# A change to a kernel

A Trainium2 kernel in raw Bass. Each change is traced through the code before it is run; then its result is given, and at the end why.

## The inputs

From the reference program:

~~~python
kernel_name = 'mk_metaformer_d1_conv_nchw512_r2_c18b30'
~~~

The reference program's inputs, by name, type and shape:

~~~text
x: float32 [8, 256, 32, 32]
L0_conv_qkv_w: float32 [768, 256, 1, 1]
L0_conv_agg_dw_w: float32 [768, 1, 5, 5]
L0_conv_agg_pw_w: float32 [768, 8, 1, 1]
L0_conv_proj_w: float32 [256, 512, 1, 1]
L0_conv_bn_gamma: float32 [256]
L0_conv_bn_beta: float32 [256]
L0_conv_bn_mean: float32 [256]
L0_conv_bn_var: float32 [256]
L0_ffn_router_w: float32 [11, 256]
L0_ffn_W1: float32 [6, 256, 341]
L0_ffn_b1: float32 [6, 341]
L0_ffn_W2: float32 [6, 341, 256]
L0_ffn_b2: float32 [6, 256]
~~~

## The kernel

This version passes the check below. Parts that the changes do not touch are left out, as marked.

~~~python
import numpy as np
from contextlib import ExitStack
import concourse.bass as bass
from concourse import mybir
F32 = mybir.dt.float32
F16 = mybir.dt.float16
U32 = mybir.dt.uint32
ALU = mybir.AluOpType
ACT = mybir.ActivationFunctionType
AX_X = mybir.AxisListType.X
P = 128
B, C, HH, WW = 8, 256, 32, 32
T = HH * WW
CT = C // P
QKV = 3 * C
QT = QKV // P
DIM = 8
TAPS = 5
E, F = 6, 341
FT = (E * F + P - 1) // P
NP_ = 11
CH = 512
NCH = T // CH
TT = T // P
HG = P // DIM
RD = P + HG
WB = 2
GB = 4
LAG = 3
X_SCALE, W_SCALE, G_SCALE = 256.0, 64.0, 16.0
LN_C_EPS, LN_T_EPS, ATT_EPS, BN_EPS = 1e-6, 1e-5, 1e-15, 1e-5
CENTER = (TAPS // 2) * TAPS + TAPS // 2
LAST_TAP = CENTER + 1
BASE_TAPS = [CENTER + TAPS, CENTER - TAPS, CENTER - 1, CENTER + 2 * TAPS, CENTER - 2 * TAPS, CENTER - 2,
             CENTER + TAPS + 1, CENTER - TAPS - 1]
def base_taps(first, m):
    return (0 if m < 2 else len(BASE_TAPS)) if first else 3
def tap_order(first, pair):
    skip = BASE_TAPS[:base_taps(first, 2 * pair)] + [CENTER, LAST_TAP]
    return [CENTER] + [t for t in range(TAPS * TAPS) if t not in skip] + [LAST_TAP, None]
def tap_ops(first, pair):
    return sum(2 * len(tap_order(first, p)) for p in range(pair))
def schedule(a, d, c, f):
    o = []
    features = iter(range(NCH * FT if f else 0))
    def second(n):
        o.append(("second", n))
        if n % FT == FT - 1:
            o.append(("final", n // FT))
    def ffn(k):
        for _ in range(k):
            n = next(features, None)
            if n is not None:
                o.append(("ffn", n))
                if n > 0:
                    o.append(("gsplit", n - 1))
                if n >= LAG:
                    second(n - LAG)
    def with_base(items):
        for item in items:
            o.append(item)
            o.extend(waiting[:at_a_time])
            del waiting[:at_a_time]
    def qkv(m):
        with_base(("qkv", m, ch) for ch in range(NCH))
    def agg(*ms):
        o.extend(("agg", m, ch) for m in ms for ch in range(NCH))
    first = d and not c
    waiting = [("base", 1, m, i) for m in range(2, QT) for i in range(base_taps(first, m))] if d else []
    at_a_time = 6 if first else 1
    def spread_out(items, every):
        for n, item in enumerate(items):
            o.append(item)
            if n % every == every - 1:
                ffn(1)
    if d:
        qkv(4)
        qkv(5)
    if a:
        o.extend([("squares", 0), ("sums", 0)])
    if a and not d:
        o.append(("weights", 0))
    if c:
        agg(4, 5)
        ffn(1)
        with_base([("kv", 1, 0), ("kv", 1, 1)])
        o.append(("mask", 1))
    if a:
        o.append(("stats", 0, 0))
    ffn(1)
    if a:
        o.extend([("stats", 0, 1), ("rnorm", 0)])
    if c:
        spread_out([("att", 1, t) for t in range(TT)], 2)
        o.append(("scale", 1))
    ffn(2)
    if a:
        o.extend([("rbc", 0, ch) for ch in range(NCH)] + [("apply", 0)])
    if a and not d:
        o.append(("weights", 1))
    if c:
        o.extend(("back", 1, ch, g) for ch in range(NCH) for g in range(2))
    ffn(1)
    if a:
        o.extend([("high", 0), ("low", 0)])
    if c:
        with_base(("proj", ch, m) for ch in range(NCH) for m in range(CT))
    ffn(1)
    if d:
        o.append(("relu_q",))
        spread_out([("tok", t) for t in range(2)], 2)
    if c:
        o.extend([("squares", 1), ("sums", 1)])
    if d:
        spread_out([("tok", t) for t in range(2, TT)], 2)
        with_base([("kv", 0, 0), ("kv", 0, 1)])
        o.append(("mask", 0))
    if c:
        o.extend([("stats", 1, 0), ("rnorm", 1)])
    ffn(1)
    if d:
        spread_out([("att", 0, t) for t in range(TT)], 2)
        o.append(("scale", 0))
    if c:
        o.extend([("rbc", 1, ch) for ch in range(NCH)] + [("apply", 1)])
    ffn(2)
    if d:
        o.extend(("back", 0, ch, g) for ch in range(NCH) for g in range(2))
    if c:
        o.extend([("high", 1), ("usum",), ("low", 1)])
    if a:
        qkv(0)
        qkv(1)
    if c:
        o.append(("logits",))
    ffn(1)
    o.extend(waiting)
    if d:
        agg(0, 1)
    waiting = [("base", 0, m, i) for m in range(2) for i in range(base_taps(not d, m))] if a else []
    ffn(2)
    if a:
        qkv(2)
    if d:
        with_base(("agg", m, ch) for m in (2, 3) for ch in range(NCH))
    o.extend(waiting)
    ffn(2)
    if c:
        o.append(("exp",))
    ffn(NCH * FT)
    if f:
        o.append(("gsplit", NCH * FT - 1))
        second(NCH * FT - LAG)
    for ch in range(NCH):
        if a:
            o.append(("qkv", 3, ch))
        if f:
            second(NCH * FT - LAG + 1 + ch)
    return o
BANKED = ("qkv", "agg", "kv", "stats", "rbc", "att", "back", "proj", "tok", "logits", "ffn")
def fills(order):
    return {it: n for n, it in enumerate([it for it in order if it[0] in BANKED])}
def past(s, k):
    return not isinstance(s, int) or s >= k
def build(nc, x, w_qkv, w_dw, w_pw, w_proj, bn, bn_rows, w_router, w1, b1, w2, b2, parts, out):
    with ExitStack() as ctx:
        def sb(name, shape, dt=F32):
            return ctx.enter_context(nc.sbuf_tensor(name, shape, dt))
        def sem(name):
            return ctx.enter_context(nc.semaphore(name))
        wqh, wql = (sb(n, [P, CT, QKV], F16) for n in ("wqh", "wql"))
        w1h, w1l = (sb(n, [P, CT, FT * P], F16) for n in ("w1h", "w1l"))
        w2h, w2l = (sb(n, [P, FT, C], F16) for n in ("w2h", "w2l"))
        wp = sb("wp", [P, 2 * CT, C])
        pw = sb("pw", [P, QT, P])
        dww = sb("dww", [P, QT, TAPS * TAPS])
        b1s = sb("b1s", [P, FT])
        b2s = sb("b2s", [P, CT, E])
        rws = sb("rws", [P, CT, NP_])
        pws = sb("pws", [P, FT + E, NP_])
        bnc = sb("bnc", [P, 4, CT])
        ident = sb("ident", [P, P])
        blk = sb("blk", [P, P])
        hm = sb("hm", [P, HG])
        mean_w = sb("mean_w", [P, P])
        spread = sb("spread", [P, P])
        iota11 = sb("iota11", [P, NP_])
        pbias = sb("pbias", [P, CT])
        xa = sb("xa", [P, CT, T])
        nrm = sb("nrm", [P, CT, T])
        xh, xl = (sb(n, [P, CT, T], F16) for n in ("xh", "xl"))
        yrs = [sb(f"yr{i}", [P, CT, T]) for i in range(2)]
        ths, tls = ([sb(f"{n}{i}", [P, CT, T], F16) for i in range(2)] for n in ("th", "tl"))
        rb = sb("rb", [P, T])
        qkvs = sb("qkvs", [P, QT, T])
        dwo = sb("dwo", [P, QT, T])
        qr = sb("qr", [P, 2, T])
        kt = sb("kt", [P, TT, 2, P])
        vt = sb("vt", [P, TT, 2, P + 2])
        ac = sb("ac", [P, 2, T])
        kvr = sb("kvr", [P, 2, P + 1])
        kvm = sb("kvm", [P, 2, RD])
        tapb = sb("tapb", [P, 2, T])
        den = sb("den", [P, TT, 2, HG])
        sum_b = sb("sum_b", [P, 2, CH])
        hb = sb("hb", [P, GB, CH])
        gh, gl = (sb(n, [P, GB, CH], F16) for n in ("gh", "gl"))
        st = [sb(f"st{i}", [P, 2, TT]) for i in range(2)]
        sv = [sb(f"sv{i}", [P, 4, TT]) for i in range(2)]
        mhalf = sb("mhalf", [P, TT])
        us = sb("us", [P, CT])
        lg = sb("lg", [P, 16])
        mx = sb("mx", [P, 8])
        ix = sb("ix", [P, 8], U32)
        rt = sb("rt", [P, 16])
        ex = sb("ex", [P, 16])
        wsel = sb("wsel", [P, 2, NP_])
        ewt = sb("ewt", [P, FT + E, NP_])
        ewr = sb("ewr", [P, FT + E])
        ews = [sb(f"ew{i}", [P, FT + E]) for i in range(2)]
        obt = sb("obt", [P, CT, E])
        ewg = [sb(f"ewg{i}", [P, FT + E]) for i in range(2)]
        obs = [sb(f"ob{i}", [P, CT]) for i in range(2)]
        w1r = dwo[:, 0:4, :].rearrange("p (k a) n -> p k (a n)", k=CT)
        wqr = dwo[:, 4:6, :].rearrange("p a n -> p (a n)")[:, 0:CT * QKV].rearrange("p (k n) -> p k n", k=CT)
        w2r = [yr[:].rearrange("p a (t n) -> p (a t) n", n=C) for yr in yrs]
        bnr = qr[:, :, 0:C]
        dacc = ctx.enter_context(nc.psum_tensor("dacc", [P, 2, T], F32))
        acc = ctx.enter_context(nc.psum_tensor("acc", [P, CT, CH], F32))
        wbk = [ctx.enter_context(nc.psum_tensor(f"wbk{i}", [P, CH], F32)) for i in range(WB)]
        wq_loaded = sem("wq_loaded")
        w1_loaded = sem("w1_loaded")
        bn_loaded = sem("bn_loaded")
        w_loaded = sem("w_loaded")
        x_loaded = sem("x_loaded")
        yr_loaded = sem("yr_loaded")
        w2_loaded = sem("w2_loaded")
        out_stored = sem("out_stored")
        mean_made = sem("mean_made")
        consts_made = sem("consts_made")
        setup_pool = sem("setup_pool")
        q_means = sem("q_means")
        w1_means = sem("w1_means")
        q_centred = sem("q_centred")
        w1_centred = sem("w1_centred")
        q_high = sem("q_high")
        w_high = sem("w_high")
        q_split = sem("q_split")
        weights_ready = sem("weights_ready")
        bn_root = sem("bn_root")
        setup_dve = sem("setup_dve")
        bank_filled = sem("bank_filled")
        bank_drained = sem("bank_drained")
        squared = [sem(f"squared{i}") for i in range(2)]
        summed = [sem(f"summed{i}") for i in range(2)]
        ln_chain = [sem(f"ln_chain{i}") for i in range(2)]
        diag_made = [sem(f"diag_made{i}") for i in range(2)]
        normed = [sem(f"normed{i}") for i in range(2)]
        high_made = [sem(f"high_made{i}") for i in range(2)]
        low_made = [sem(f"low_made{i}") for i in range(2)]
        taps = sem("taps")
        tap_scaled = sem("tap_scaled")
        tap_added = sem("tap_added")
        kvm_made = [sem(f"kvm_made{i}") for i in range(2)]
        rden_made = [sem(f"rden_made{i}") for i in range(2)]
        att_scaled = [sem(f"att_scaled{i}") for i in range(2)]
        q_relued = sem("q_relued")
        y_made = sem("y_made")
        u_made = sem("u_made")
        max_made = sem("max_made")
        exp_made = sem("exp_made")
        route = sem("route")
        g_high = sem("g_high")
        g_scaled = sem("g_scaled")
        g_low = sem("g_low")
        summed_up = sem("summed_up")
        acc_drained = sem("acc_drained")
        out_made = sem("out_made")
        ew_chain = sem("ew_chain")
        pool_gate = sem("pool_gate")
        dve_gate = sem("dve_gate")
        SEED = 4
        NB = CT * NCH
        ROUTE = 13
        block = ctx.enter_context(nc.Block())
        KINDS = [(1, 0, 0, 0), (1, 1, 0, 0), (1, 1, 1, 0), (1, 1, 1, 1), (0, 1, 1, 1), (0, 0, 1, 1), (0, 0, 0, 1)]
        FULL = KINDS[3]
        ORD = {k: schedule(*k) for k in KINDS}
        FIL = {k: fills(o) for k, o in ORD.items()}
        NF = {k: len(f) for k, f in FIL.items()}
        assert all(n % WB == 0 for n in NF.values()) and B % 2 == 0
        def tail(it):
            return min(NF[k] - (FIL[k][it] + 1) for k in KINDS[:4])
        def is_first(j):
            return isinstance(j, int) and j == 0
        def taps_done(j, pair):
            if is_first(j):
                return tap_ops(True, pair)
            return j * tap_ops(False, QT // 2) + (tap_ops(True, QT // 2) - tap_ops(False, QT // 2)
                                                  + tap_ops(False, pair))
        def base_done(j, m):
            def before(first, m):
                return sum(base_taps(first, i) for i in range(m))
            if is_first(j):
                return before(True, m)
            return j * before(False, QT) + (before(True, QT) - before(False, QT) + before(False, m))
        def drained_qkv(kind, base, d, m):
            if d == 1 and m < 4:
                return base - tail(("qkv", m, NCH - 1))
            return base + (FIL[kind]["qkv", m, NCH - 1] + 1)
        def clip(tap):
            dy, dx = tap // TAPS - TAPS // 2, tap % TAPS - TAPS // 2
            oy, iy, ny = max(0, -dy), max(0, dy), HH - abs(dy)
            ox, ix, nx = max(0, -dx), max(0, dx), WW - abs(dx)
            return (slice(oy, oy + ny), slice(ox, ox + nx)), (slice(iy, iy + ny), slice(ix, ix + nx))
        def run_steps(eng, step):
            base = 0
            for s in range(3):
                step(KINDS[s], s, s % 2, base)
                base += NF[KINDS[s]]
            pairs = (B - 4) // 2
            with eng.Fori(0, pairs) as it:
                step(FULL, it * 2 + 3, 1, it * (2 * NF[FULL]) + base)
                step(FULL, it * 2 + 4, 0, it * (2 * NF[FULL]) + (base + NF[FULL]))
            base += 2 * pairs * NF[FULL]
            for s in range(3 + 2 * pairs, B + 3):
                kind = KINDS[max(3, 4 + s - B)]
                step(kind, s, s % 2, base)
                base += NF[kind]
        @block.sync
        def _(sp):
            sp.dma_start(wqr, w_qkv.rearrange("(k p) n -> p k n", p=P)).then_inc(wq_loaded, 16)
            sp.dma_start(xa[:], x[0].rearrange("(k p) n -> p k n", p=P)).then_inc(x_loaded, 16)
            sp.dma_start(w1r, w1.rearrange("(k p) n -> p k n", p=P)).then_inc(w1_loaded, 16)
            sp.dma_start(rws[:], w_router.rearrange("(k p) n -> p k n", p=P)).then_inc(w1_loaded, 16)
            sp.dma_start(bnc[:], bn).then_inc(bn_loaded, 16)
            for i in range(2):
                sp.dma_start(bnr[:, i, :], bn_rows[i:i + 1, :].to_broadcast([P, C])).then_inc(bn_loaded, 16)
            sp.dma_start(wp[:], w_proj.rearrange("(k p) n -> p k n", p=P)).then_inc(bn_loaded, 16)
            for i in range(2):
                sp.dma_start(w2r[i], w2.rearrange("(i t p) n -> i p t n", p=P, i=2)[i]).then_inc(w2_loaded, 16)
            sp.dma_start(dww[:], w_dw.rearrange("(k p) n -> p k n", p=P)).then_inc(w_loaded, 16)
            for g in range(HG):
                sp.dma_start(pw[g * DIM:(g + 1) * DIM, :, :], w_pw.rearrange("i (m n) -> i m n", m=QT)
                             ).then_inc(w_loaded, 16)
            sp.dma_start(b2s[:], b2.rearrange("(k p) n -> p k n", p=P)).then_inc(w_loaded, 16)
            sp.dma_start(b1s[:], b1).then_inc(w_loaded, 16)
            sp.dma_start(pws[:], parts.rearrange("p (t n) -> p t n", n=NP_)).then_inc(w_loaded, 16)
            sp.wait_ge(weights_ready, 1)
            for i in range(2):
                sp.dma_start(yrs[i][:], x[i].rearrange("(k p) n -> p k n", p=P)).then_inc(yr_loaded, 16)
            def step(kind, s, par, base):
                if kind[0] and (not isinstance(s, int) or s < B - 1):
                    sp.wait_ge(normed[0], s * 2 + 2)
                    sp.dma_start(xa[:], x[bass.ds(s + 1, 1)].rearrange("o (k p) n -> p (o k) n", p=P)
                                 ).then_inc(x_loaded, 16)
                if kind[3]:
                    jf = s - 3
                    yr = yrs[1 - par]
                    for c in range(NCH):
                        sp.wait_ge(out_made, jf * NB + (SEED + (c + 1) * CT))
                        sp.dma_start(out[bass.ds(jf, 1), :, c * CH:(c + 1) * CH].rearrange("o (k p) n -> p (o k) n", p=P),
                                     yr[:, :, c * CH:(c + 1) * CH]).then_inc(out_stored, 16)
                    if not isinstance(s, int) or s <= B:
                        sp.wait_ge(out_stored, jf * (16 * NCH) + 16 * NCH)
                        sp.dma_start(yr[:], x[bass.ds(s - 1, 1)].rearrange("o (k p) n -> p (o k) n", p=P)
                                     ).then_inc(yr_loaded, 16)
# ... lines 368 to 370 left out
        def _(pe):
# ... lines 372 to 388 left out
            def step(kind, s, par, base):
# ... lines 390 to 394 left out
                for it in ORD[kind]:
# ... lines 396 to 479 left out
                    elif what == "logits":
                        pe.wait_ge(u_made, j * 2 + 2)
                        for k in range(CT):
                            last = nc.tensor.matmul(b[:, 0:NP_], us[:, k:k + 1].to_broadcast([P, P]), rws[:, k, :],
                                                    start=(k == 0), stop=(k == CT - 1))
                    elif what == "ffn":
                        f = it[1]
                        c, t = f // FT, f % FT
# ... lines 488 to 491 left out
            def split_product(dst, wh, wl, dh, dl, m, c):
                parts = [(w, d, k) for w, d in ((wh, dh), (wh, dl), (wl, dh)) for k in range(CT)]
                for i, (w, d, k) in enumerate(parts):
                    last = nc.tensor.matmul(dst, w[:, k, m * P:(m + 1) * P], d[:, k, c * CH:(c + 1) * CH],
                                            start=(i == 0), stop=(i == len(parts) - 1))
                return last
            def second(kind, jf, base, f):
                c, t = f // FT, f % FT
                pe.wait_ge(g_low, jf * (NCH * FT) + (f + 1))
                if t == 0:
                    pe.wait_ge(acc_drained, jf * NB + (SEED + c * CT))
                for m in range(CT):
                    for i, (w, d) in enumerate(((w2h, gh), (w2h, gl), (w2l, gh))):
                        last = nc.tensor.matmul(acc[:, m, :], w[:, t, m * P:(m + 1) * P], d[:, f % GB, :],
                                                start=(t == 0 and i == 0), stop=(t == FT - 1 and i == 2),
                                                skip_group_check=True)
                if t == FT - 1:
                    last.then_inc(summed_up, 1)
            run_steps(pe, step)
        @block.scalar
        def _(act):
            act.wait_ge(consts_made, 1)
            act.sem_inc(acc_drained, SEED)
            def step(kind, s, par, base):
# ... lines 516 to 521 left out
                for it in ORD[kind]:
# ... lines 523 to 555 left out
                    if what == "high":
                        L = it[1]
# ... lines 558 to 562 left out
                    if what == "gsplit":
                        f = it[1]
                        if f == 0:
                            act.wait_ge(route, jf * ROUTE + ROUTE)
                        act.wait_ge(bank_drained, base + (FIL[kind]["ffn", f] + 1))
                        w = ewg[1 - par][:, f % FT:f % FT + 1]
                        nc.scalar.activation(gh[:, f % GB, :], hb[:, f % GB, :], ACT.Copy, scale=w).then_inc(g_high, 1)
                        continue
                    if what == "squares":
                        L = it[1]
# ... lines 573 to 585 left out
                    if what == "usum":
# ... lines 587 to 592 left out
                        continue
                    if what == "exp":
                        act.wait_ge(max_made, j + 1)
                        nc.scalar.activation(ex[:, 0:NP_], lg[:, 0:NP_], ACT.Exp, bias=rt[:, 0:1],
# ... lines 597 to 667 left out
                    elif what == "logits":
                        last = nc.scalar.activation(lg[:, 0:NP_], b[:, 0:NP_], ACT.Copy)
                    elif what == "ffn":
                        f = it[1]
                        last = nc.scalar.activation(hb[:, f % GB, :], b[:], ACT.Gelu, bias=b1s[:, f % FT:f % FT + 1],
# ... lines 673 to 676 left out
        def _(pool):
            chain = [0]
            def after(ins):
                chain[0] += 1
                ins.then_inc(setup_pool, 1)
                pool.wait_ge(setup_pool, chain[0])
# ... lines 683 to 697 left out
                                 allow_small_or_imprecise_dtypes=True))
            nc.gpsimd.memset(ex[:], 0.0).then_inc(consts_made, 1)
            pool.sem_inc(out_made, SEED)
            def norm_sums(L, s, jj, src):
                if L == 0:
                    pool.wait_ge(x_loaded, jj * 16 + 16)
                else:
                    pool.wait_ge(y_made, jj * NB + NB)
                if past(s, 3):
                    pool.wait_ge(u_made, s * 2 - 4)
                nc.gpsimd.tensor_tensor(rb[:, :], src[:, 0, :], src[:, 1, :], ALU.add).then_inc(summed[L], 1)
                pool.wait_ge(squared[L], jj * 2 + 2)
                nc.gpsimd.tensor_tensor(nrm[:, 0, :], nrm[:, 0, :], nrm[:, 1, :], ALU.add).then_inc(summed[L], 1)
            def norm_scale(L, jj, eps, kind, base):
                pool.wait_ge(bank_drained, base + (FIL[kind]["stats", L, 1 - L] + 1))
                m, q = st[L][:, 0, :], st[L][:, 1, :]
                nc.gpsimd.tensor_tensor(sv[L][:, 0, :], m, m, ALU.mult).then_inc(ln_chain[L], 1)
                pool.wait_ge(ln_chain[L], jj * 4 + 1)
                nc.gpsimd.tensor_tensor(sv[L][:, 1, :], q, sv[L][:, 0, :], ALU.subtract).then_inc(ln_chain[L], 1)
                pool.wait_ge(ln_chain[L], jj * 4 + 2)
                pool.sem_inc(pool_gate, 1)
                nc.gpsimd.tensor_scalar(sv[L][:, 2, :], sv[L][:, 1, :], 1.0, eps, ALU.mult, ALU.add
                                        ).then_inc(ln_chain[L], 1)
                pool.wait_ge(ln_chain[L], jj * 4 + 3)
                nc.gpsimd.tensor_tensor(sv[L][:, 3, :], sv[L][:, 2, :], mhalf[:], ALU.pow).then_inc(ln_chain[L], 1)
                pool.wait_ge(ln_chain[L], jj * 4 + 4)
                nc.gpsimd.tensor_tensor(rb[:].rearrange("p (t n) -> p t n", n=P),
                                        ident[:].unsqueeze(1).to_broadcast([P, TT, P]),
                                        sv[L][:, 3, :].unsqueeze(2).to_broadcast([P, TT, P]),
                                        ALU.mult).then_inc(diag_made[L], 1)
            def norm_apply(L, src, kind, base):
                pool.wait_ge(bank_drained, base + (FIL[kind]["rbc", L, NCH - 1] + 1))
                for m in range(CT):
                    nc.gpsimd.tensor_tensor(nrm[:, m, :], src[:, m, :], rb[:, :], ALU.mult).then_inc(normed[L], 1)
            def mask_kv(h, kind, base):
                pool.wait_ge(bank_drained, base + (FIL[kind]["kv", h, 1] + 1))
                pool.sem_inc(pool_gate, 1)
                for g in range(2):
                    nc.gpsimd.tensor_tensor(kvm[:, g, 0:P], kvr[:, g, 0:P], blk[:], ALU.mult).then_inc(kvm_made[h], 1)
                    nc.gpsimd.tensor_scalar(kvm[:, g, P:RD], hm[:], kvr[:, g, P:P + 1], 0.0, ALU.mult, ALU.add
                                            ).then_inc(kvm_made[h], 1)
            def scale_att(h, jj):
                for c in range(NCH):
                    pool.wait_ge(rden_made[h], jj * 2 + (c + 1))
                    tl = slice(c * (CH // P), (c + 1) * (CH // P))
                    v = kt[:, tl].rearrange("p t g (h i) -> p (t g h) i", i=DIM)
                    r = den[:, tl].rearrange("p t g h -> p (t g h)").unsqueeze(2).to_broadcast([P, CH // P * 2 * HG, DIM])
                    nc.gpsimd.tensor_tensor(v, v, r, ALU.mult).then_inc(att_scaled[h], 1)
            def lows(L, jj, high, low):
                for m in range(CT):
                    pool.wait_ge(high_made[L], jj * 2 + (m + 1))
                    nc.gpsimd.tensor_tensor(low[:, m, :], nrm[:, m, :], high[:, m, :], ALU.subtract
                                            ).then_inc(low_made[L], 1)
            def step(kind, s, par, base):
                j = s - 2
                jf = s - 3
                for it in ORD[kind]:
                    what = it[0]
                    if what == "sums":
                        norm_sums(it[1], s, (s, j)[it[1]], (xa, yrs[par])[it[1]])
                    elif what == "base":
                        d, m, i = it[1:]
                        done = base_done(s - d, m)
                        pool.wait_ge(tap_scaled, done + (i + 1))
                        d3 = dwo[:, m, :].rearrange("p (y x) -> p y x", x=WW)
                        if i == 0:
                            pool.sem_inc(pool_gate, 1)
                            ins = nc.gpsimd.memset(d3[:, HH - 1:HH, :], 0.0)
                        else:
                            pool.wait_ge(tap_added, done + i)
                            (oy, ox), (iy, ix) = clip(BASE_TAPS[i])
                            t3 = tapb[:, i % 2, :].rearrange("p (y x) -> p y x", x=WW)
                            ins = nc.gpsimd.tensor_tensor(d3[:, oy, ox], d3[:, oy, ox], t3[:, iy, ix], ALU.add)
                        ins.then_inc(tap_added, 1)
                    elif what == "low":
                        L = it[1]
                        lows(L, (s, j)[L], (xh, ths[par])[L], (xl, tls[par])[L])
                    elif what == "rnorm":
                        norm_scale(it[1], (s, j)[it[1]], (LN_C_EPS, LN_T_EPS)[it[1]], kind, base)
                    elif what == "apply":
                        L = it[1]
                        norm_apply(L, (xa, yrs[par])[L], kind, base)
                    elif what == "mask":
                        mask_kv(it[1], kind, base)
                    elif what == "scale":
                        scale_att(it[1], s - 1 - it[1])
                    elif what == "proj":
                        c, m = it[1:]
                        if c == 0 and m == 0:
                            pool.wait_ge(yr_loaded, j * 16 + 16)
                        pool.wait_ge(bank_drained, base + (FIL[kind][it] + 1))
                        v = yrs[par][:, m, c * CH:(c + 1) * CH]
                        nc.gpsimd.tensor_tensor(v, v, sum_b[:, m, :], ALU.add).then_inc(y_made, 1)
                    elif what == "final":
                        c = it[1]
                        for m in range(CT):
                            pool.wait_ge(acc_drained, jf * NB + (SEED + c * CT + m + 1))
                            v = yrs[1 - par][:, m, c * CH:(c + 1) * CH]
                            nc.gpsimd.tensor_tensor(v, v, sum_b[:, m, :], ALU.add).then_inc(out_made, 1)
                    elif what == "gsplit":
                        f = it[1]
                        pool.wait_ge(g_high, jf * (NCH * FT) + (f + 1))
                        pool.sem_inc(pool_gate, 1)
                        nc.gpsimd.tensor_scalar(hb[:, f % GB, :], hb[:, f % GB, :], ewg[1 - par][:, f % FT:f % FT + 1],
                                                0.0, ALU.mult, ALU.add).then_inc(g_scaled, 1)
                        pool.wait_ge(g_scaled, jf * (NCH * FT) + (f + 1))
                        nc.gpsimd.tensor_tensor(gl[:, f % GB, :], hb[:, f % GB, :], gh[:, f % GB, :], ALU.subtract
                                                ).then_inc(g_low, 1)
            run_steps(pool, step)
        @block.vector
        def _(dve):
            dve.wait_ge(q_means, 1)
            for k in range(CT):
                nc.vector.tensor_tensor(wqr[:, k, 0:CH], wqr[:, k, 0:CH], wbk[0][:], ALU.subtract).then_inc(q_centred, 1)
                nc.vector.tensor_tensor(wqr[:, k, CH:QKV], wqr[:, k, CH:QKV], wbk[1][:, 0:QKV - CH], ALU.subtract
                                        ).then_inc(q_centred, 1)
            dve.wait_ge(bn_loaded, 64)
            nc.vector.tensor_scalar(bnr[:, 1, :], bnr[:, 1, :], BN_EPS, None, ALU.add).then_inc(setup_dve, 1)
            nc.vector.tensor_scalar(bnc[:, 3, :], bnc[:, 3, :], BN_EPS, None, ALU.add).then_inc(setup_dve, 1)
            dve.wait_ge(q_high, 1)
            nc.vector.scalar_tensor_tensor(out=wql[:], in0=wqr, scalar=W_SCALE, in1=wqh[:],
                                           op0=ALU.mult, op1=ALU.subtract).then_inc(q_split, 1)
            dve.wait_ge(w1_means, 1)
            for k in range(CT):
                nc.vector.tensor_tensor(w1r[:, k, :], w1r[:, k, :], dacc[:].rearrange("p a n -> p (a n)"), ALU.subtract
                                        ).then_inc(w1_centred, 1)
                nc.vector.tensor_tensor(rws[:, k, :], rws[:, k, :], acc[:, 0, 0:NP_], ALU.subtract
                                        ).then_inc(w1_centred, 1)
            dve.wait_ge(bn_root, 2)
            nc.vector.reciprocal(bnr[:, 1, :], bnr[:, 1, :]).then_inc(setup_dve, 1)
            nc.vector.reciprocal(bnc[:, 3, :], bnc[:, 3, :]).then_inc(setup_dve, 1)
            dve.wait_ge(setup_dve, 4)
            nc.vector.tensor_tensor(bnr[:, 0, :], bnr[:, 0, :], bnr[:, 1, :], ALU.mult).then_inc(setup_dve, 1)
            nc.vector.tensor_tensor(bnc[:, 0, :], bnc[:, 0, :], bnc[:, 3, :], ALU.mult).then_inc(setup_dve, 1)
            dve.wait_ge(setup_dve, 6)
            nc.vector.tensor_tensor(bnc[:, 2, :], bnc[:, 2, :], bnc[:, 0, :], ALU.mult).then_inc(setup_dve, 1)
            nc.vector.tensor_tensor(wp[:], wp[:], bnr[:, 0, :].unsqueeze(1).to_broadcast([P, 2 * CT, C]), ALU.mult
                                    ).then_inc(setup_dve, 1)
            dve.wait_ge(setup_dve, 7)
            nc.vector.tensor_tensor(pbias[:], bnc[:, 1, :], bnc[:, 2, :], ALU.subtract).then_inc(setup_dve, 1)
            dve.wait_ge(w_high, 1)
            nc.vector.scalar_tensor_tensor(out=w1l[:], in0=w1r, scalar=W_SCALE, in1=w1h[:],
                                           op0=ALU.mult, op1=ALU.subtract).then_inc(setup_dve, 1)
            dve.wait_ge(w_high, 3)
            for i in range(2):
                tl = slice(i * (FT // 2), (i + 1) * (FT // 2))
                nc.vector.scalar_tensor_tensor(out=w2l[:, tl], in0=w2r[i], scalar=W_SCALE, in1=w2h[:, tl],
                                               op0=ALU.mult, op1=ALU.subtract).then_inc(setup_dve, 1)
            dve.wait_ge(consts_made, 1)
            dve.wait_ge(w_loaded, 16 * (4 + HG))
            nc.vector.tensor_tensor(pw[:], pw[:], blk[:].unsqueeze(1).to_broadcast([P, QT, P]), ALU.mult
                                    ).then_inc(setup_dve, 1)
            dve.wait_ge(setup_dve, 13)
            nc.vector.memset(rt[:], 0.0).then_inc(weights_ready, 1)
            def rden_task(h, c, j, par, kind, base):
                dve.wait_ge(bank_drained, base + (FIL[kind]["att", h, (c + 1) * (CH // P) - 1] + 1))
                tl = slice(c * (CH // P), (c + 1) * (CH // P))
                nc.vector.reciprocal(den[:, tl], den[:, tl]).then_inc(rden_made[h], 1)
            def max_task(j, kind, base):
                dve.wait_ge(bank_drained, base + (FIL[kind]["logits",] + 1))
                dve.sem_inc(dve_gate, 1)
                nc.vector.max(mx[:], lg[:]).then_inc(route, 1)
                dve.wait_ge(route, j * ROUTE + 1)
                dve.sem_inc(dve_gate, 1)
                nc.vector.max_index(ix[:], mx[:], lg[:]).then_inc(route, 1)
                nc.vector.tensor_scalar(rt[:, 0:1], mx[:, 0:1], -1.0, None, ALU.mult).then_inc(max_made, 1)
            def route_task(j):
                dve.wait_ge(exp_made, j * 2 + 2)
                nc.vector.reciprocal(rt[:, 4:5], rt[:, 1:2]).then_inc(route, 1)
                dve.wait_ge(route, j * ROUTE + 3)
                nc.vector.tensor_scalar(rt[:, 6:8], rt[:, 2:4], rt[:, 4:5], None, ALU.mult, ALU.add,
                                        accum_out=rt[:, 8:9]).then_inc(route, 1)
                nc.vector.tensor_copy(rt[:, 12:14], ix[:, 0:2]).then_inc(route, 1)
                dve.wait_ge(route, j * ROUTE + 5)
                nc.vector.reciprocal(rt[:, 9:10], rt[:, 8:9]).then_inc(route, 1)
                dve.wait_ge(route, j * ROUTE + 6)
                nc.vector.tensor_scalar(rt[:, 10:12], rt[:, 6:8], rt[:, 9:10], None, ALU.mult).then_inc(route, 1)
                dve.wait_ge(route, j * ROUTE + 7)
                for i in range(2):
                    ins = nc.vector.tensor_scalar(wsel[:, i, :], iota11[:], rt[:, 12 + i:13 + i], rt[:, 10 + i:11 + i],
                                                  ALU.is_equal, ALU.mult)
                ins.then_inc(route, 1)
                dve.wait_ge(route, j * ROUTE + 8)
                nc.vector.tensor_tensor(wsel[:, 0, :], wsel[:, 0, :], wsel[:, 1, :], ALU.add).then_inc(route, 1)
                dve.wait_ge(route, j * ROUTE + 9)
            def ew_task(j, par):
                nc.vector.tensor_tensor(ewt[:], pws[:], wsel[:, 0, :].unsqueeze(1).to_broadcast([P, FT + E, NP_]),
                                        ALU.mult).then_inc(ew_chain, 1)
                dve.wait_ge(ew_chain, j * 2 + 1)
                nc.vector.reduce_sum(ewr[:], ewt[:], axis=AX_X).then_inc(ew_chain, 1)
                dve.wait_ge(ew_chain, j * 2 + 2)
                nc.vector.scalar_tensor_tensor(out=ews[par][:], in0=ewr[:], scalar=1e-6, in1=ewr[:],
                                               op0=ALU.is_gt, op1=ALU.mult).then_inc(route, 1)
                dve.wait_ge(route, j * ROUTE + 10)
                nc.vector.tensor_tensor(obt[:], b2s[:], ews[par][:, FT:FT + E].unsqueeze(1).to_broadcast([P, CT, E]),
                                        ALU.mult).then_inc(route, 1)
                dve.wait_ge(route, j * ROUTE + 11)
                nc.vector.reduce_sum(obs[par][:], obt[:], axis=AX_X).then_inc(route, 1)
                dve.wait_ge(route, j * ROUTE + 12)
                nc.vector.tensor_scalar(ewg[par][:], ews[par][:], G_SCALE, None, ALU.mult).then_inc(route, 1)
            TASKS = {44: (2, lambda *a: rden_task(1, 0, *a)), 47: (2, lambda *a: rden_task(1, 1, *a)),
                     104: (1, lambda *a: rden_task(0, 0, *a)), 107: (1, lambda *a: rden_task(0, 1, *a)),
                     128: (2, lambda j, p, k, b: max_task(j, k, b)),
                     136: (2, lambda j, p, k, b: (route_task(j), ew_task(j, p)))}
            def step(kind, s, par, base):
                j = s - 2
                if not kind[1]:
                    for t in sorted(TASKS):
                        stage, task = TASKS[t]
                        if kind[stage]:
                            task(j, par, kind, base)
                    return
                jj = s - 1
                first = is_first(jj)
                d = taps_done(jj, 0)
                n = 0
                for pair in range(QT // 2):
                    for tap in tap_order(first, pair):
                        for m in (2 * pair, 2 * pair + 1):
                            if n in TASKS and kind[TASKS[n][0]]:
                                TASKS[n][1](j, par, kind, base)
                            a3 = dacc[:, m % 2, :].rearrange("p (y x) -> p y x", x=WW)
                            o3 = dwo[:, m, :].rearrange("p (y x) -> p y x", x=WW)
                            i3 = qkvs[:, m, :].rearrange("p (y x) -> p y x", x=WW)
                            if not first or n > 1:
                                dve.wait_ge(taps, d + (n - 1))
                            if tap is None:
                                ins = nc.vector.tensor_copy(o3[:, :, WW - 1:WW], a3[:, :, WW - 1:WW])
                            elif tap == CENTER:
                                w = dww[:, m, tap:tap + 1]
                                if base_taps(first, m):
                                    dve.wait_ge(tap_added, base_done(jj, m + 1))
                                    ins = nc.vector.scalar_tensor_tensor(out=dacc[:, m % 2, :], in0=qkvs[:, m, :],
                                                                         scalar=w, in1=dwo[:, m, :],
                                                                         op0=ALU.mult, op1=ALU.add)
                                else:
                                    dve.wait_ge(bank_drained, drained_qkv(kind, base, 1, m))
                                    ins = nc.vector.tensor_scalar(dacc[:, m % 2, :], qkvs[:, m, :], w, None, ALU.mult)
                            else:
                                (oy, ox), (iy, ix) = clip(tap)
                                dst = o3 if tap == LAST_TAP else a3
                                ins = nc.vector.scalar_tensor_tensor(
                                    out=dst[:, oy, ox], in0=i3[:, iy, ix], scalar=dww[:, m, tap:tap + 1],
                                    in1=a3[:, oy, ox], op0=ALU.mult, op1=ALU.add)
                            ins.then_inc(taps, 1)
                            n += 1
            run_steps(dve, step)
def partition_table():
    partitions = [(6,), (5, 1), (4, 2), (4, 1, 1), (3, 3), (3, 2, 1), (3, 1, 1, 1), (2, 2, 2), (2, 2, 1, 1),
                  (2, 1, 1, 1, 1), (1, 1, 1, 1, 1, 1)]
    w = np.zeros((NP_, E), np.float32)
    for i, part in enumerate(partitions):
        for k, size in enumerate(part):
            w[i, k] = size / 6
    table = np.zeros((P, FT + E, NP_), np.float32)
    for t in range(FT):
        for p in range(P):
            f = t * P + p
            if f < E * F:
                table[p, t] = w[:, f // F]
    table[:, FT:] = w.T[None]
    return table.reshape(P, (FT + E) * NP_)
def kernel(x, L0_conv_qkv_w, L0_conv_agg_dw_w, L0_conv_agg_pw_w, L0_conv_proj_w, L0_conv_bn_gamma, L0_conv_bn_beta,
           L0_conv_bn_mean, L0_conv_bn_var, L0_ffn_router_w, L0_ffn_W1, L0_ffn_b1, L0_ffn_W2, L0_ffn_b2):
    import concourse.bacc as bacc
    from concourse.bass_utils import run_bass_kernel_spmd
    def by_part(a):
        a = np.asarray(a)
        return a.reshape(C // DIM, 3, DIM, -1).transpose(1, 0, 2, 3).reshape(QKV, -1)
    w1 = np.zeros((C, FT * P), np.float32)
    w1[:, :E * F] = np.asarray(L0_ffn_W1).transpose(1, 0, 2).reshape(C, E * F)
    b1 = np.zeros((FT * P,), np.float32)
    b1[:E * F] = np.asarray(L0_ffn_b1).reshape(-1)
    w2 = np.zeros((FT * P, C), np.float32)
    w2[:E * F] = np.asarray(L0_ffn_W2).reshape(E * F, C)
    gamma, beta, mean, var = (np.asarray(a) for a in (L0_conv_bn_gamma, L0_conv_bn_beta, L0_conv_bn_mean,
                                                      L0_conv_bn_var))
    arrays = {
        "x": np.asarray(x).reshape(B, C, T),
        "w_qkv": by_part(L0_conv_qkv_w).T,
        "w_dw": by_part(L0_conv_agg_dw_w),
        "w_pw": by_part(L0_conv_agg_pw_w).T,
        "w_proj": np.asarray(L0_conv_proj_w).reshape(C, 2 * C).T,
        "bn": np.stack([gamma, beta, mean, var]).reshape(4, CT, P).transpose(2, 0, 1),
        "bn_rows": np.stack([gamma, var]),
        "w_router": np.asarray(L0_ffn_router_w).T,
        "w1": w1,
        "b1": b1.reshape(FT, P).T,
        "w2": w2,
        "b2": np.asarray(L0_ffn_b2).T,
        "parts": partition_table(),
    }
    arrays = {n: np.ascontiguousarray(a) for n, a in arrays.items()}
    nc = bacc.Bacc("TRN2", target_bir_lowering=False, num_devices=1, dynamic_dma_scratch_size=1024)
    args = [nc.dram_tensor(n, a.shape, F32, kind="ExternalInput").ap() for n, a in arrays.items()]
    out = nc.dram_tensor("out", (B, C, T), F32, kind="ExternalOutput").ap()
    build(nc, *args, out)
    r = run_bass_kernel_spmd(nc, [arrays], core_ids=[0])
    return np.asarray(r.results[0]["out"]).reshape(B, C, HH, WW)
~~~

## The check

Each version is built for the chip and then run in the instruction-level simulator with its race detector on. The run must end, and the outputs must be finite and agree with the reference within bounds. A version can fail by a data race, a semaphore race, a deadlock, NaN or inf, wrong values, a read of memory that it has not written, or a refusal by the build. The simulator fills memory that was never written with NaN and refuses most reads of bytes that still belong to an earlier tile.

## Change 1, to the kernel above

~~~diff
--- before.py
+++ after.py
@@ -83,7 +83,9 @@
     if c:
         agg(4, 5)
         ffn(1)
+        at_a_time = 2
         with_base([("kv", 1, 0), ("kv", 1, 1)])
+        at_a_time = 1
         o.append(("mask", 1))
     if a:
         o.append(("stats", 0, 0))
@@ -141,12 +143,12 @@
     ffn(2)
     if a:
         qkv(2)
+    ffn(0)
+    if c:
+        o.append(("exp",))
     if d:
         with_base(("agg", m, ch) for m in (2, 3) for ch in range(NCH))
     o.extend(waiting)
-    ffn(2)
-    if c:
-        o.append(("exp",))
     ffn(NCH * FT)
     if f:
         o.append(("gsplit", NCH * FT - 1))
@@ -895,10 +897,10 @@
                 nc.vector.reduce_sum(obs[par][:], obt[:], axis=AX_X).then_inc(route, 1)
                 dve.wait_ge(route, j * ROUTE + 12)
                 nc.vector.tensor_scalar(ewg[par][:], ews[par][:], G_SCALE, None, ALU.mult).then_inc(route, 1)
-            TASKS = {44: (2, lambda *a: rden_task(1, 0, *a)), 47: (2, lambda *a: rden_task(1, 1, *a)),
-                     104: (1, lambda *a: rden_task(0, 0, *a)), 107: (1, lambda *a: rden_task(0, 1, *a)),
-                     128: (2, lambda j, p, k, b: max_task(j, k, b)),
-                     136: (2, lambda j, p, k, b: (route_task(j), ew_task(j, p)))}
+            TASKS = {42: (2, lambda *a: rden_task(1, 0, *a)), 46: (2, lambda *a: rden_task(1, 1, *a)),
+                     100: (1, lambda *a: rden_task(0, 0, *a)), 103: (1, lambda *a: rden_task(0, 1, *a)),
+                     122: (2, lambda j, p, k, b: max_task(j, k, b)),
+                     130: (2, lambda j, p, k, b: (route_task(j), ew_task(j, p)))}
             def step(kind, s, par, base):
                 j = s - 2
                 if not kind[1]:
~~~

### Trace

1. Hunks in diff order.
 - Hunk 1, `schedule`: `at_a_time` is 2 around the `("kv", 1, …)` items, then 1. It touches the order of `base` items, hence `dwo`, `tapb`, `tap_scaled`, `tap_added`.
 - Hunk 2: `ffn(2)` becomes `ffn(0)` and `("exp",)` moves ahead of the agg of m=2,3. It touches `lg`, `rt`, `ex`, `max_made`, `exp_made`, and the bank order through `fills`.
 - Hunk 3: `TASKS` keys move 44→42, 47→46, 104→100, 107→103, 128→122, 136→130. It touches `den`, `mx`, `ix`, `rt`, `wsel`, `ewg`, `obs`, `route`, `rden_made`, `max_made`.

2. Hunk 1, names. `with_base` reads `at_a_time` from the enclosing function at call time. The block runs under `if c:`, where `first = d and not c` is false, so the earlier value was 1 and the reset to 1 restores it. The KINDS[1] value of 6 is untouched.

3. Hunk 1, order. For FULL, `waiting` holds 3 items for each of m=2..5, 12 in all. `qkv(4)`, `qkv(5)` release four: (2,0),(2,1),(2,2),(3,0). The kv pair formerly released (3,1),(3,2); now it releases (3,1),(3,2),(4,0),(4,1). The four proj items release the other four, so nothing is left for kv 0. The order among bases is unchanged, so `base_done` and the waits `done + (i + 1)` and `done + i` still name the same increments.

4. Can base (4,0) overwrite `dwo[:, 4]` while the previous image's agg still reads it? `agg(4, 5)` precedes the kv items in every ORD with c, and the base items follow the kv items. Scalar's base branch and its bank drains are left out, so its exact waits cannot be quoted. By ORD, Scalar handles both agg fills before this base. Pool's `memset` of row 31 waits on `tap_scaled` from that base. Base 5 arrives later still. The source, `qkvs[:, 4]`, is filled by `qkv(4)` at the head of the step. The printed order keeps writer after reader.

5. Does Pool stall in a loop here? Pool waits `tap_scaled` for (4,1) before `mask`; Scalar produces it after draining kv(1,1), needing only earlier `tap_added` counts for `tapb`. No Vector tap of this step is needed, so `mask`, then att 1, proceeds.

6. Hunk 2, counts. `ffn(0)` emits nothing; `ffn(NCH * FT)` later emits the rest of the 32 features. In FULL, 24 features precede this point, so the final call issues 8. Set sizes in NF are unchanged. After qkv 2 the same fills remain, only permuted, so `tail` keeps its values.

7. Hunk 3, trip counts. Not first: a pair has 25−3−2+3=23 taps, 46 instructions; total 138. First: 52+36+36=124. Would keys 122 and 130 be skipped or fired wrongly in the first image? Key 130 exceeds 123, but both are stage 2, and `kind[2]` is 0 in KINDS[1]. Keys 100 and 103, stage 1, lie below 124. Every task runs once per image; the `not kind[1]` branch runs the sorted keys in the same order.

8. Can earlier tasks deadlock? At n=42 and 46 Vector waits for att 1 drains. What precedes them in ORD needs agg(4,5) of the previous image and bases, not this image's taps. At n=100 and 103 it waits for att 0; predecessors include `scale` 1, needing `rden_made[1]` from n≤46. At 122 it waits for logits; predecessors include `scale` 0 (n=103) and qkv 0,1, which overwrite pair 0's inputs, finished by n=46. All counts are already issued.

9. Exp against Vector: Scalar blocks at exp until n=122. Vector needs, before 122, the bases of m=4,5, complete by proj, and the drains of step 8. Items before exp add agg 0,1 (n=46) and qkv 2 (n=92). Items after it, agg 2,3 and the rest of base 0 among them, serve later work. At n=130 `route_task` waits `exp_made`, which needs only `max_made` from 122. The loop does not close.

10. Can `ew_task` at 130 hit live data? It writes `ewg[par]`; this step's gsplit reads `ewg[1 - par]`. The former readers of `ewg[par]` belong to step s−1; Pool's waited `g_scaled` there precedes `apply` 1, then high, usum, logits and max. Scalar's own reads precede exp. The Trainium skill states Scalar and Vector queues are strict FIFO, and demands semaphores for same-engine reads; the chain `route` 1..13 is unaltered.

11. Insertion among taps: tasks touch neither `dacc` nor `dwo`, and each tap after the first image's first two still waits `d + (n - 1)`. No operand or shape is new.

12. Weighing: no fault follows from the printed lines. The riskiest access is base (4,0) into `dwo[:, 4]`, closed by `agg(4, 5)` standing ahead of the kv items, with Scalar's own wait unprinted. The forecast is a pass.

Verdict before the run: it passes the check (chance of passing: 90 in 100).

### Result

The version passed the check.

## Why change 1 passed

A near version deadlocked:

~~~text
DeadlockException: Deadlock detected!
simulate(): machine quiescent with 64 timeline(s) still parked — deadlock:
  core 0 I-11579: parked on SemWait { wait: SyncWait { sync_type: semaphore, id: 150, ant_name: Some("exp_made"), wait_mode: sem_ge_imm, wait_value: Some(2), wait_reg: None }, receive_overhead_ns: 7 }
  core 0 I-13584: parked on SemWait { wait: SyncWait { sync_type: semaphore, id: 131, ant_name: Some("normed0"), wait_mode: sem_ge_reg, wait_value: None, wait_reg: Some("SP_tmp_102") }, receive_overhead_ns: 0 }
[cut]
~~~

From that version to this one:

~~~diff
--- before.py
+++ after.py
@@ -898,8 +898,8 @@
                 dve.wait_ge(route, j * ROUTE + 12)
                 nc.vector.tensor_scalar(ewg[par][:], ews[par][:], G_SCALE, None, ALU.mult).then_inc(route, 1)
-            TASKS = {44: (2, lambda *a: rden_task(1, 0, *a)), 47: (2, lambda *a: rden_task(1, 1, *a)),
-                     104: (1, lambda *a: rden_task(0, 0, *a)), 107: (1, lambda *a: rden_task(0, 1, *a)),
-                     136: (2, lambda j, p, k, b: max_task(j, k, b)),
-                     136: (2, lambda j, p, k, b: (route_task(j), ew_task(j, p)))}
+            TASKS = {42: (2, lambda *a: rden_task(1, 0, *a)), 46: (2, lambda *a: rden_task(1, 1, *a)),
+                     100: (1, lambda *a: rden_task(0, 0, *a)), 103: (1, lambda *a: rden_task(0, 1, *a)),
+                     122: (2, lambda j, p, k, b: max_task(j, k, b)),
+                     130: (2, lambda j, p, k, b: (route_task(j), ew_task(j, p)))}
             def step(kind, s, par, base):
                 j = s - 2
~~~

The easiest place to break is the `TASKS` dict, because its keys are slots in the tap loop. A Python dict keeps one value per key, so two tasks with the same key silently become one. The passing version gives `max_task` the key 122 and `route_task` with `ew_task` the key 130. Both are distinct and below 138, the tap operations of a non-first image.

The near version wrote `136:` twice, so the second entry replaced `max_task`. Nothing then increments `max_made`, and Scalar's `act.wait_ge(max_made, j + 1)` never clears for `("exp",)`. Vector's `dve.wait_ge(exp_made, j * 2 + 2)` in `route_task` therefore never clears either. For j = 0 the value is 2, exactly the printed `exp_made` wait; the printed `normed0` wait, on an `SP_tmp` register, is likely Sync's `sp.wait_ge(normed[0], s * 2 + 2)` in the loop, a follower.

In the passing version Vector issues `max_task` before `route_task`. Moving `exp` ahead of agg 2,3 is safe because nothing that Vector needs up to key 122 stands behind `exp`: the att 0 and logits drains come ahead of it, and the bases of m=4,5 were queued by proj. The rule is from the code and Python; the message confirms the wait.

The trace in hindsight. The forecast was right. Steps 7 to 9 decided it: 46 tap operations per pair, 138 in all, 124 for the first image, and `max_task` at 122 ahead of `route_task` at 130, so exp can be met. Step 7's "Every task runs once per image" holds only because the six keys differ, which it did not spell out; that is the point on which the near version failed. Recounting bears out the 12 bases, 24 features before the point and 8 after, and `route` 1..13. One point was false without harm: step 1 says that hunk 2 touches the bank order through `fills`, and step 6 calls the fills after qkv 2 "only permuted". `exp` and `base` are not in `BANKED`, and agg 2,3, the last 8 ffn and qkv 3 stand in the same order before and after, so `fills` returns the same numbers. Step 4 rested on Scalar's left-out base branch; the pass settles that order for the simulator only, and a chip was not run.

To carry over. When a table maps loop slots to tasks, check that every key is distinct and reached by the loop in each image where its stage is on, then follow each task's semaphore to the engine that waits on it.
